# A change to a kernel

A Trainium2 kernel in Tile. Each change is traced through the code before it is run; then its result is given, and at the end why.

## The reference

~~~python
import numpy as np
import jax
import jax.numpy as jnp
def _softmax(x, axis=-1):
    return jax.nn.softmax(x, axis=axis)
def _gelu(x):
    return jax.nn.gelu(x, approximate=True)
def _silu(x):
    return jax.nn.silu(x)
def _sigmoid(x):
    return jax.nn.sigmoid(x)
def _layernorm(x, axis=-1, eps=1e-5):
    m = jnp.mean(x, axis=axis, keepdims=True)
    v = jnp.var(x, axis=axis, keepdims=True)
    return (x - m) / jnp.sqrt(v + eps)
def _scatter_add(tgt, idx, src, axis=0):
    return tgt.at[idx].add(src)
def _segment_sum(src, seg, n):
    return jax.ops.segment_sum(src, seg, n)
kernel_name = 'mk_adj_preln_d2_adj_256_83421f'
def setup_inputs(seed: int = 0):
    np.random.seed(seed)
    _w = jnp.asarray
    def _rec_inputs():
        import jax
        import jax.numpy as jnp
        _gk = jax.random.key(seed)
        x = -0.0005207 + 1.001 * jax.random.normal(jax.random.fold_in(_gk, 1), (8, 2048, 256), jnp.float32)
        _a = jax.random.bernoulli(jax.random.fold_in(_gk, 2), 0.015625, (2048, 2048))
        _a = jnp.logical_or(_a, jnp.swapaxes(_a, -1, -2))
        _a = jnp.logical_or(_a, jnp.eye(2048, dtype=bool))
        adj = _a.astype(jnp.int32)
        return x, adj
    x, adj = _rec_inputs()
    def _L0_gnn_setup():
        import jax, jax.numpy as jnp
        import numpy as np
        import math
        CHUNK = 256
        NUM_HEADS = 4
        EPS = 1e-05
        key = jax.random.key(seed)
        ks = jax.random.split(key, 12)
        B, N, F = (4, 2048, 256)
        x = jax.random.normal(ks[0], (B, N, F), dtype=jnp.float32)
        adj_matrix = jax.random.randint(ks[1], (N, N), 0, 2, dtype=jnp.int32)
        s = 1.0 / math.sqrt(F)
        Wq = jax.random.normal(ks[2], (F, F), dtype=jnp.float32) * s
        bq = jnp.zeros((F,), dtype=jnp.float32)
        Wk = jax.random.normal(ks[3], (F, F), dtype=jnp.float32) * s
        bk = jnp.zeros((F,), dtype=jnp.float32)
        Wv = jax.random.normal(ks[4], (F, F), dtype=jnp.float32) * s
        bv = jnp.zeros((F,), dtype=jnp.float32)
        Wo = jax.random.normal(ks[5], (F, F), dtype=jnp.float32) * s
        bo = jnp.zeros((F,), dtype=jnp.float32)
        gamma = jnp.ones((F,), dtype=jnp.float32)
        beta = jnp.zeros((F,), dtype=jnp.float32)
        return {'x': x, 'adj_matrix': adj_matrix, 'Wq': Wq, 'bq': bq, 'Wk': Wk, 'bk': bk, 'Wv': Wv, 'bv': bv, 'Wo': Wo, 'bo': bo, 'gamma': gamma, 'beta': beta}
    _L0_gnn_all = _L0_gnn_setup()
    _L0_gnn_in = {k: v for k, v in _L0_gnn_all.items() if k in ('Wq', 'bq', 'Wk', 'bk', 'Wv', 'bv', 'Wo', 'bo', 'gamma', 'beta', )}
    del _L0_gnn_all
    def _L1_gnn_setup():
        import jax, jax.numpy as jnp
        import numpy as np
        IN_DIM = 256
        OUT_DIM = 64
        NUM_HEADS = 4
        ALPHA = 0.2
        NEG_INF = -9000000000000000.0
        key = jax.random.key(seed)
        k1, k2, k3, k4 = jax.random.split(key, 4)
        B, N = (4, 2048)
        h = jax.random.normal(k1, (B, N, IN_DIM), dtype=jnp.float32)
        adj = jax.random.randint(k2, (N, N), 0, 2, dtype=jnp.int32)
        W = jax.random.normal(k3, (IN_DIM, NUM_HEADS * OUT_DIM), dtype=jnp.float32) * (1.0 / np.sqrt(IN_DIM))
        a = jax.random.normal(k4, (2 * OUT_DIM,), dtype=jnp.float32) * (1.0 / np.sqrt(2 * OUT_DIM))
        return {'h': h, 'adj': adj, 'W': W, 'a': a}
    _L1_gnn_all = _L1_gnn_setup()
    _L1_gnn_in = {k: v for k, v in _L1_gnn_all.items() if k in ('W', 'a', )}
    del _L1_gnn_all
    return {
        "x": x,
        "adj": adj,
        "L0_gnn_Wq": _L0_gnn_in["Wq"],
        "L0_gnn_bq": _L0_gnn_in["bq"],
        "L0_gnn_Wk": _L0_gnn_in["Wk"],
        "L0_gnn_bk": _L0_gnn_in["bk"],
        "L0_gnn_Wv": _L0_gnn_in["Wv"],
        "L0_gnn_bv": _L0_gnn_in["bv"],
        "L0_gnn_Wo": _L0_gnn_in["Wo"],
        "L0_gnn_bo": _L0_gnn_in["bo"],
        "L0_gnn_gamma": _L0_gnn_in["gamma"],
        "L0_gnn_beta": _L0_gnn_in["beta"],
        "L1_gnn_W": _L1_gnn_in["W"],
        "L1_gnn_a": _L1_gnn_in["a"],
    }
def reference(x, adj, L0_gnn_Wq, L0_gnn_bq, L0_gnn_Wk, L0_gnn_bk, L0_gnn_Wv, L0_gnn_bv, L0_gnn_Wo, L0_gnn_bo, L0_gnn_gamma, L0_gnn_beta, L1_gnn_W, L1_gnn_a):
    import jax
    import jax.numpy as jnp
    def _L0_gnn_ref(x, adj_matrix, Wq, bq, Wk, bk, Wv, bv, Wo, bo, gamma, beta):
        import jax, jax.numpy as jnp
        import numpy as np
        import math
        CHUNK = 256
        NUM_HEADS = 4
        EPS = 1e-05
        B, N, Fin = x.shape
        H = NUM_HEADS
        Dout = Wq.shape[0]
        Dh = Dout // H
        Nc = N // CHUNK
        q = (x @ Wq.T + bq).reshape(B, N, H, Dh).transpose(0, 2, 1, 3)
        k = (x @ Wk.T + bk).reshape(B, N, H, Dh).transpose(0, 2, 1, 3)
        v = (x @ Wv.T + bv).reshape(B, N, H, Dh).transpose(0, 2, 1, 3)
        kc = k.reshape(B, H, Nc, CHUNK, Dh)
        vc = v.reshape(B, H, Nc, CHUNK, Dh)
        scores = jnp.einsum('bhnd,bhjcd->bhnjc', q, kc) / jnp.sqrt(jnp.asarray(Dh, dtype=q.dtype))
        scores = jnp.clip(scores, -10.0, 10.0)
        mask = adj_matrix.reshape(N, Nc, CHUNK)[None, None]
        scores = jnp.where(mask == 0, jnp.asarray(-10.0, scores.dtype), scores)
        attn = jax.nn.softmax(scores, axis=-1)
        ctx = jnp.einsum('bhnjc,bhjcd->bhnd', attn, vc)
        ctx = ctx.transpose(0, 2, 1, 3).reshape(B, N, Dout)
        out = ctx @ Wo.T + bo
        out = out + x
        mu = jnp.mean(out, axis=-1, keepdims=True)
        var = jnp.mean(jnp.square(out - mu), axis=-1, keepdims=True)
        out = (out - mu) * jax.lax.rsqrt(var + EPS) * gamma + beta
        return out
    def _L1_gnn_ref(h, adj, W, a):
        import jax, jax.numpy as jnp
        import numpy as np
        IN_DIM = 256
        OUT_DIM = 64
        NUM_HEADS = 4
        ALPHA = 0.2
        NEG_INF = -9000000000000000.0
        B, N, _ = h.shape
        H, D = (NUM_HEADS, OUT_DIM)
        q = (h @ W).reshape(B, N, H, D)
        a_src, a_dst = (a[:D], a[D:])
        e_src = jnp.einsum('bnhd,d->bnh', q, a_src)
        e_dst = jnp.einsum('bnhd,d->bnh', q, a_dst)
        e = e_src[:, :, None, :] + e_dst[:, None, :, :]
        e = jnp.where(e >= 0, e, ALPHA * e)
        mask = (adj > 0)[None, :, :, None]
        e = jnp.where(mask, e, NEG_INF)
        attn = jax.nn.softmax(e, axis=2)
        h_prime = jnp.einsum('bijh,bjhd->bihd', attn, q)
        return jax.nn.elu(h_prime.reshape(B, N, H * D))
    h = jnp.maximum(_layernorm(x, axis=-1), 0.0)
    x = x + _L0_gnn_ref(h, adj, L0_gnn_Wq, L0_gnn_bq, L0_gnn_Wk, L0_gnn_bk, L0_gnn_Wv, L0_gnn_bv, L0_gnn_Wo, L0_gnn_bo, L0_gnn_gamma, L0_gnn_beta)
    h = jnp.maximum(_layernorm(x, axis=-1), 0.0)
    x = x + _L1_gnn_ref(h, adj, L1_gnn_W, L1_gnn_a)
    return x
_drawn_inputs = setup_inputs
def setup_inputs(seed=0):
    import zlib
    import numpy as np
    out = dict(_drawn_inputs(seed))
    spreads = {'L0_gnn_bq': (0.0, 0.8),
     'L0_gnn_bk': (0.0, 0.8),
     'L0_gnn_bv': (0.0, 0.1),
     'L0_gnn_bo': (0.0, 0.401),
     'L0_gnn_gamma': (1.0, 0.2),
     'L0_gnn_beta': (0.0, 0.1)}
    factors = {'L1_gnn_a': 4.396}
    for name, (base, spread) in spreads.items():
        noise = np.random.default_rng([zlib.crc32(name.encode()), seed]).standard_normal(out[name].shape)
        drawn = base * np.exp(spread * noise) if base else spread * noise
        out[name] = jnp.asarray(drawn.astype(out[name].dtype))
    for name, factor in factors.items():
        out[name] = (out[name] * factor).astype(out[name].dtype)
    return out
~~~

## The kernel

This version passes the check below. Parts that the changes do not touch are left out, as marked.

~~~python
from contextlib import ExitStack
import concourse.bass as bass
import concourse.tile as tile
from concourse import mybir
from concourse.masks import make_identity
from concourse._compat import with_exitstack
F32 = mybir.dt.float32
BF16 = mybir.dt.bfloat16
I32 = mybir.dt.int32
FP8 = mybir.dt.float8e5
AF = mybir.ActivationFunctionType
ALU = mybir.AluOpType
PSUM = bass.MemoryType.PSUM
P = 128
# ... lines 15 to 19 left out
def bcast(ap, axis, n):
    ap = ap.unsqueeze(axis)
    shape = list(ap.shape)
    shape[axis] = n
    return ap.broadcast_to(shape)
def mean_rstd(nc, small, mv, n, tag):
    rstd = small.tile([P, n], F32, tag=tag, name=tag)
    nc.vector.tensor_scalar(rstd, mv[:, :, 1], EPS, None, ALU.add)
    nc.scalar.activation(rstd, rstd, AF.Sqrt)
    nc.vector.reciprocal(rstd, rstd)
    return rstd
def row_stats(nc, small, mv, row):
    st = small.tile([P, 6], F32, tag="st", name="st")
    nc.vector.bn_stats(st, row)
    nc.vector.bn_aggr(mv, st)
@with_exitstack
def layers(
    ctx, tc, x, adj, Wq, bq, Wk, bk, Wv, bv, Wo, bo, gamma, beta, W, a, x1, out, ident, dram, verdict
):
    nc = tc.nc
    B, N, F = x.shape
    H = 4
    DH = F // H
    QB = 512
    HALF = 2 * QB
    NQB = N // QB
    NKT = N // P
    NCH = N // 256
    NT = QB // P
    FC = F // P
    const = ctx.enter_context(tc.tile_pool(name="const_l", bufs=1))
    big = ctx.enter_context(tc.tile_pool(name="big", bufs=2))
    small = ctx.enter_context(tc.tile_pool(name="small", bufs=2))
    ctx.enter_context(tc.manual_schedule())
    first_layer = ctx.enter_context(ExitStack())
    weights_of = first_layer.enter_context(tc.tile_pool(name="first_e", bufs=10))
    psum = first_layer.enter_context(tc.tile_pool(name="first_psum", bufs=1, space=PSUM))
    rest = []
    def pair(dtype=F32):
        n = QB if dtype == F32 else 2 * QB
        return psum.tile([P, 2, n], dtype, tag="big", name="big", bufs=3)
# ... lines 61 to 67 stand in the diff
        xb = big.tile([P, NT, F], F32, tag="x", name="x", bufs=3)
        queue.dma_start(xb, rows[blk * QB : (blk + 1) * QB, :].rearrange("(t p) f -> p t f", p=P))
        return xb
    def ahead(rows, queue):
        coming = load(rows, 0, queue)
        for blk in range(NQB):
            xb = coming
            if blk + 1 < NQB:
                coming = load(rows, blk + 1, queue)
            yield xb
    power = const.tile([P, 1], F32, tag="power", name="power")
    nc.vector.memset(power, -0.5)
    def norms():
        rstd = small.tile([P, NKT], F32, tag="rstd", name="rstd", bufs=3)
        off = small.tile([P, NKT], F32, tag="off", name="off", bufs=3)
        return rstd, off
    def roots(mv, rstd, off, of):
        nc.gpsimd.tensor_scalar(rstd[:, of], mv[:, of, 1], EPS, None, ALU.add)
        nc.gpsimd.tensor_tensor(rstd[:, of], rstd[:, of], power.broadcast_to([P, of.stop - of.start]), ALU.pow)
        nc.gpsimd.tensor_scalar(off[:, of], mv[:, of, 0], -1.0, None, ALU.mult)
        nc.gpsimd.tensor_tensor(off[:, of], off[:, of], rstd[:, of], ALU.mult)
    def normal(xb, blk, two, norm):
        rstd, off = norm
        hs = []
        for t in (2 * two, 2 * two + 1):
            n = blk * NT + t
            h = big.tile([P, F], F32, tag="h", name="h", bufs=3)
            nc.scalar.activation(
                h, xb[:, t, :], AF.Relu, scale=rstd[:, n : n + 1], bias=off[:, n : n + 1]
            )
            hs.append(h)
        return hs
    def narrow(to, lhsT, rhs, start, stop):
        for j in range(0, P, 32):
            nc.tensor.matmul(to[j : j + 32], lhsT[:, j : j + 32], rhs, start=start, stop=stop)
    def flip(to, tile):
        nc.tensor.transpose(to, tile, ident)
    def turn(hs, two, hT):
        ps = aux().rearrange("p (t c r) -> p c t r", t=2, c=FC)
        for u in range(2):
            for c in range(FC):
                flip(ps[:, c, u, :], hs[u][:, c * P : (c + 1) * P])
        nc.scalar.copy(
            hT[:, :, two * 256 : (two + 1) * 256].rearrange("p c (t r) -> p c t r", t=2), ps
        )
    def block_turned(xb, blk, norm, hT):
        hs = normal(xb, blk, 0, norm)
        yield True
        turn(hs, 0, hT)
        hs = normal(xb, blk, 1, norm)
        yield
        turn(hs, 1, hT)
        yield
    def sides(rhs, two, hT):
        ps = aux().rearrange("p (t f) -> p t f", t=2)
        for u in range(2):
            t = 2 * two + u
            for ic in range(FC):
                narrow(
                    ps[:, u, :],
                    hT[:, ic, t * P : (t + 1) * P],
# ... lines 129 to 133 left out
    aside = []
    quiet = []
    here = [-3]
    def later(k=1):
        n = here[0]
        while here[0] < n + k:
            yield False
# ... lines 141 to 148 left out
    def advance(all_of=True, mask_first=False):
        moved = all_of and tick()
        for steps_of in sorted(aside, key=lambda steps_of: mask_first and steps_of is not all_limits):
            got = next(steps_of, aside)
            if got is aside:
                aside.remove(steps_of)
            moved = moved or got is not False
            if got is None:
                if here[0] < 0:
                    aside.append(aside.pop(aside.index(steps_of)))
                break
        return moved
    def drain(until=lambda: False):
        while not until() and advance():
            pass
    limit = const.tile([P, NQB, NKT, QB], FP8, tag="limit", name="limit")
    below = const.tile([P, NQB, 2 * NT], I32, tag="below", name="below")
    made = []
    identb = const.tile([P, P], BF16, tag="identb", name="identb")
# ... lines 168 to 172 left out
    def limits():
        parts = [(qb, t, half) for qb in range(NQB) for t in range(NT) for half in range(2)]
        def fetch(k):
            qb, t, half = parts[k]
# ... lines 177 to 180 left out
        def cast(k):
            m = masks[:, k % 2, :]
            nc.scalar.copy(m, raws[k])
            qb, t, half = parts[k]
# ... lines 185 to 192 left out
        for k, (qb, t, half) in enumerate(parts):
# ... lines 194 to 213 left out
    def block(b, blk, xb, turned, qs, ks, vs):
        def due(*slots):
            return b == 0 or here[0] >= first_of(b) + slots[blk]
        while not due(*TURN):
            yield False
        hT = big.tile([P, FC, QB], F32, tag="hT", name="hT", bufs=1)
# ... lines 220 to 258 left out
    def batch(b):
        qkv[b] = ([], [], [])
        rstd, off = norm_of[b] = norms()
        mv = small.tile([P, NKT, 2], F32, tag="mv", name="mv", bufs=1)
        ready, turned = [], []
# ... lines 264 to 267 left out
        def statistics():
            for blk in range(NQB):
# ... lines 270 to 275 left out
                xb = load(x[b], blk)
# ... lines 277 to 284 left out
        for blk in range(NQB):
# ... lines 286 to 332 left out
        ps = aux()[:, :F]
# ... lines 334 to 339 left out
    def scores(qb, kt, hp, qs, ks):
        ps = pair()
# ... lines 342 to 350 left out
        e = weights_of.tile([P, 2, QB], F32, tag="E", name="E")
        nc.vector.scalar_tensor_tensor(
            e, ps, -0.5, bcast(limit[:, qb, kt, :], 1, 2), ALU.max, ALU.min
        )
        return e
    def exponential(e):
        nc.scalar.activation(e, e, AF.Exp, scale=0.25 * EDGE)
    def weigh(kt, part, es, vs, both, first):
        for h in range(H):
            mine = slice(h * DH + 32 * part, h * DH + 32 * part + 32)
            nc.tensor.matmul(
                both[part][32 * h : 32 * h + 32, :],
                vs[kt // NT][:, kt % NT, mine],
# ... lines 364 to 372 left out
    def divide(sums):
        s = big.tile([P, QB], F32, tag="s", name="s", bufs=1)
        nc.scalar.copy(s, sums)
        got = small.tile([P, 16], F32, tag="sum", name="sum")
        nc.sync.dma_start(got, s[0:P:32, :].rearrange("h (j i) -> h j i", i=16))
        return got
    def spread(got):
        nc.vector.reciprocal(got, got)
        held = dram.tile([H, QB], F32, tag="inv", name="inv", bufs=3)
        nc.sync.dma_start(held.rearrange("h (j i) -> (h j) i", i=16), got)
        r = big.tile([P, QB], F32, tag="r", name="r", bufs=1)
        for h in range(H):
            nc.sync.dma_start(r[32 * h : 32 * h + 32, :], held[h, :].partition_broadcast(32))
        return r
    def accumulate(acc, both, r, first):
        to = acc if first else heads_tile("c", "c")
        for part in range(2):
            nc.vector.tensor_tensor(to[:, part, :], both[part], r, ALU.mult)
        if not first:
            nc.gpsimd.tensor_tensor(acc, acc, to, ALU.add)
    def finish(b, qb, acc):
        rstd, off = norm_of[b]
        xb = load(x[b], qb)
        n = here[0]
        while here[0] < n + 1:
            yield False
        yield True
        o = big.tile([P, NT, F], F32, tag="o", name="o")
        for t in range(NT):
            i = qb * NT + t
            nc.scalar.activation(
                o[:, t, :], xb[:, t, :], AF.Relu, scale=rstd[:, i : i + 1], bias=off[:, i : i + 1]
            )
        nc.gpsimd.tensor_tensor(o, o, bcast(brow["o"], 1, NT), ALU.add)
        yield True
        while here[0] < n + 3:
            yield False
        mv = small.tile([P, NT, 2], F32, tag="mv2", name="mv2")
        for two in range(NT // 2):
            ps = aux().rearrange("p (t f) -> p t f", t=2)
            for u in range(2):
                t = 2 * two + u
                for part in range(2):
                    narrow(
                        ps[:, u, :],
                        acc[:, part, t * P : (t + 1) * P],
                        wT["o"][:, part, :],
                        start=(part == 0),
                        stop=(part == 1),
                    )
            mine = o[:, 2 * two : 2 * two + 2, :]
            nc.vector.tensor_tensor(mine, mine, ps, ALU.add)
        yield
        for t in range(NT):
            row_stats(nc, small, mv[:, t, :], o[:, t, :])
        rstd2 = small.tile([P, NT], F32, tag="rstd2", name="rstd2")
        off2 = small.tile([P, NT], F32, tag="off2", name="off2")
        roots(mv, rstd2, off2, slice(0, NT))
        yield from later()
        for t in range(NT):
            nc.scalar.activation(
                o[:, t, :], o[:, t, :], AF.Identity,
                scale=rstd2[:, t : t + 1], bias=off2[:, t : t + 1],
            )
        for k in range(3):
            if k == 1:
                xb = load(x[b], qb)
            yield from later()
            more = (bcast(brow["gamma"], 1, NT), bcast(brow["beta"], 1, NT), xb)[k]
            nc.gpsimd.tensor_tensor(o, o, more, ALU.add if k else ALU.mult)
        nc.gpsimd.dma_start(
            x1[b][qb * QB : (qb + 1) * QB, :].rearrange("(t p) f -> p t f", p=P), o
        )
# ... lines 446 to 456 stand in the diff
        a_sb = big.tile([P, 4, DH], F32, tag="h", name="a", bufs=3)[:, :2, :]
        nc.sync.dma_start(a_sb, a.rearrange("(s d) -> s d", s=2).partition_broadcast(P))
        yield True
        wa = const.tile([P, FC, 32], F32, tag="wa", name="wa")
        nc.gpsimd.memset(wa, 0.0)
        for ic in range(FC):
            for s in range(2):
                prod = big.tile([P, H, DH], F32, tag="h", name="prod", bufs=3)
                nc.gpsimd.tensor_tensor(
                    prod, w[:, ic, :].rearrange("p (h d) -> p h d", h=H), bcast(a_sb[:, s, :], 1, H), ALU.mult
                )
                yield from later(2)
                nc.vector.tensor_reduce(
                    wa[:, ic, H * s : H * s + H], prod, mybir.AxisListType.X, ALU.add
                )
        shared["w"], shared["wa"] = w, wa
    def sources(held, h, **place):
        es = []
        for half in range(2):
            e = big.tile([P, HALF], F32, name="es", **place)
            nc.sync.dma_start(
                e,
                held[h, 2 * half : 2 * half + 2, :, :]
                .rearrange("b c p -> (b c p)")
                .partition_broadcast(P),
# ... lines 482 to 501 stand in the diff
                    nc.tensor.matmul(
                        ps[32 * c : 32 * c + 32, :],
                        wa[:, ic, :],
                        hT[:, ic, c * P : (c + 1) * P],
                        start=(ic == 0),
                        stop=(ic == FC - 1),
                    )
            nc.scalar.copy(er[:, blk, :], ps)
            hTs.append(hT)
            yield
        ends = small.tile([P, 2], F32, tag="ends", name="ends")
        nc.vector.tensor_reduce(ends[:, 0:1], er, mybir.AxisListType.XY, ALU.max)
        nc.vector.tensor_reduce(ends[:, 1:2], er, mybir.AxisListType.XY, ALU.min)
        held = dram.tile([2 * H, NQB, NT, P], F32, tag=f"er{b}", name=f"er{b}")
        for c in range(NT):
# ... lines 517 to 529 stand in the diff
        nc.vector.tensor_reduce(top, each[:, 0, : 2 * H, :], mybir.AxisListType.X, ALU.max)
        nc.vector.tensor_reduce(low, each[:, 1, : 2 * H, :], mybir.AxisListType.X, ALU.min)
        off_s = small.tile([P, H], F32, tag="off_s", name="off_s")
        nc.scalar.activation(off_s, top[:, :H], AF.Copy, scale=-0.8)
        off_d = small.tile([P, H], F32, tag="off_d", name="off_d")
        nc.scalar.activation(off_d, top[:, H:], AF.Copy, scale=-1.0)
        nc.gpsimd.tensor_tensor(spans[:, b, :], top, low, ALU.subtract)
        nc.gpsimd.tensor_tensor(least[:, b, :], top[:, :H], low[:, H:], ALU.add)
        yield True
        ps = aux().rearrange("p (b k) -> p b k", k=P)
        for blk in range(NQB):
            flip(ps[:, blk, :], er[:, blk, :])
        ed = ps.rearrange("p b (c k) -> p (b c) k", k=32)[:, :, H : 2 * H]
        far = small.tile([P, NKT, H], F32, tag="far", name="far")
        nc.vector.scalar_tensor_tensor(far, ed, -0.8, bcast(off_s, 1, NKT), ALU.mult, ALU.add)
        logs = small.tile([P, NKT // 2, 2, H], F32, tag="logs", name="logs", bufs=1)
        nc.vector.tensor_tensor(
            logs.rearrange("p n s h -> p (n s) h"), ed, bcast(off_d, 1, NKT), ALU.add
        )
        yield
        quot = small.tile([P, NKT // 2, H], F32, tag="quot", name="quot")
        nc.gpsimd.tensor_tensor(quot, logs[:, :, 0, :], logs[:, :, 1, :], ALU.subtract)
        nc.scalar.activation(far, far, AF.Exp)
        share = small.tile([P, NKT // 2, 2, H], F32, tag="share", name="share")
        nc.scalar.activation(share, logs, AF.Exp)
        yield True
        nc.scalar.activation(quot, quot, AF.Exp)
        yield True
        if b == 0:
            following[0] = sources(held, 0, tag="q", bufs=4)
        while b == 0 and here[0] < (B - 1) * NQB * NCH + 3 * NCH + 4:
# ... lines 561 to 570 stand in the diff
                    ps.rearrange("p t (h d) -> p (t h) d", h=H),
                    bcast(flat[:, n : n + 2, :].rearrange("p t h -> p (t h)"), 2, DH),
                    ALU.mult,
# ... lines 574 to 582 stand in the diff
        for two in range(NKT // 2):
            mine = limit[:, qb, 2 * two : 2 * two + 2, :]
            nc.scalar.activation(mine, mine, AF.Relu, scale=2.0 * FULL, saturate=False)
            yield True
    def last_batch():
        yield from batch(B - 1)
        yield from sources_of(W, a)
        yield from preparation(0)
    steps = [(b, qb, c) for b in range(B) for qb in range(NQB) for c in range(NCH)]
    aside += [first_batch, all_limits]
    for _ in range(6):
        advance()
    aside.append(bias())
    accs = {}
    def prepared(step):
        b, qb, c = step
        drain(lambda: qb in made and b in qkv and len(qkv[b][1]) > c // 2 and len(qkv[b][0]) > qb)
        qs, ks, _ = qkv[b]
        tiles = [[scores(qb, 2 * c + k, hp, qs, ks) for hp in range(2)] for k in range(2)]
        for e in tiles[0]:
            exponential(e)
        yield tiles
        for e in tiles[1]:
            exponential(e)
        added = []
        for hp in range(2):
            both = heads_tile("add", "add")
            nc.gpsimd.tensor_tensor(both, tiles[0][hp], tiles[1][hp], ALU.add)
            added.append(both)
        yield added
    weights = {}
    for n in range(-2, len(steps)):
        here[0] = n
        if n >= 0:
            b, qb, c = steps[n]
            if n == 0:
                aside.sort(key=lambda steps_of: steps_of is all_limits)
            b1 = 1 if n == 1 else b + 2 if (qb, c) == (NQB - 1, NCH - 2) else B
            if b1 < B:
                aside.append(batch(b1) if b1 + 1 < B else last_batch())
            if b == B - 1 and c == NCH - 2:
                aside.append(fill(qb))
            drain(lambda: len(qkv[b][2]) > c // 2)
            both = banks("both")
            def contexts(k):
                for part in range(2):
                    weigh(2 * c + k, part, weights[n][0][k], qkv[b][2], both, k == 0)
            contexts(0)
        if n < NQB * NCH or qb == NQB - 1 or qb == 0 and c < NCH // 2:
            advance(n < 0)
        coming = prepared(steps[n + 2]) if n + 2 < len(steps) else iter(())
        weights[n + 2] = [next(coming, None)]
        inside = -1 <= n < len(steps) - 1
        if inside:
            sums = pair()[:, 0, :]
            add_up(weights[n + 1][1], sums)
            got = divide(sums)
        weights[n + 2].append(next(coming, None))
        if n >= 0:
            contexts(1)
            if c == 0:
                accs[qb] = heads_tile("acc", "acc")
            accumulate(accs[qb], both, r, c == 0)
            weights.pop(n)
            if c == NCH - 1:
                quiet.append(finish(b, qb, accs[qb]))
        if inside:
            r = spread(got)
        advance(mask_first=0 <= n < NCH)
    inverse_most = const.tile([P, 4 * B], F32, tag="most", name="most")
    def nears(near, es, h, off_s):
        for half in range(2):
            nc.scalar.activation(
# ... lines 656 to 668 stand in the diff
            own = slice(h * DH + 32 * part, h * DH + 32 * part + 32)
            for blk in range(NQB):
                nc.tensor.matmul(
                    acc[part][32 * blk : 32 * blk + 32, :],
                    qn[jt // NT][:, jt % NT, own],
                    e[:, blk, :],
                    start=(jt == 0),
                    stop=(jt == NKT - 1),
                )
    def add_up_rows(jt, blocks, for_sums, den, first, last):
        for blk in range(NQB):
            nc.tensor.matmul(
                den[32 * blk : 32 * blk + 32, :],
                for_sums[:, jt, :],
                blocks[blk],
# ... lines 684 to 762 stand in the diff
        weigh_rows(jt, h, now, qn, acc)
        m = jt // 2
# ... lines 765 to 777 stand in the diff
                    ts[half], ts[half], now[:, 2 * half : 2 * half + 2, :], ALU.add
                )
            due.append((s + LAG, jt, [ts[blk // 2][:, blk % 2, :] for blk in range(NQB)]))
        if jt == NKT - 1:
# ... lines 782 to 799 stand in the diff
    nc.vector.tensor_reduce(worst[:, 0:1], spans, mybir.AxisListType.XY, ALU.max)
    nc.vector.tensor_reduce(worst[:, 1:2], least, mybir.AxisListType.XY, ALU.min)
    nc.vector.tensor_reduce(worst[:, 2:3], inverse_most, mybir.AxisListType.X, ALU.max)
    lowest = small.tile([P, 1], I32, tag="lowest", name="lowest", bufs=1)
    nc.vector.tensor_reduce(lowest, below, mybir.AxisListType.XY, ALU.min)
    nc.vector.tensor_copy(worst[:, 3:4], lowest)
    for k, (bound, op) in enumerate(
        ((60.0, ALU.is_gt), (-12.0, ALU.is_lt), (1e26, ALU.is_gt), (0.0, ALU.is_lt))
    ):
        nc.vector.tensor_scalar(bad[:, k : k + 1], worst[:, k : k + 1], bound, None, op)
    ps = aux()
    nc.tensor.matmul(ps[:1, :4], ones[:, 0:1], bad, start=True, stop=True)
    total = small.tile([1, 1], F32, tag="total", name="total", bufs=1)
    nc.vector.tensor_reduce(total, ps[:1, :4], mybir.AxisListType.X, ALU.add)
    nc.vector.tensor_scalar(verdict, total, 0.0, None, ALU.is_gt)
@with_exitstack
def gat_layer(ctx, tc, x1, adj, W, a, out, ident):
    nc = tc.nc
    B, N, F = out.shape
    H = 4
    D = F // H
    BLK = 512
    NB = N // BLK
    NT = BLK // P
    NI = N // P
    FC = F // P
    const = ctx.enter_context(tc.tile_pool(name="a_const", bufs=1))
    rows = ctx.enter_context(tc.tile_pool(name="a_rows", bufs=5))
    wide = ctx.enter_context(tc.tile_pool(name="a_wide", bufs=3))
    work = ctx.enter_context(tc.tile_pool(name="a_work", bufs=2))
    small = ctx.enter_context(tc.tile_pool(name="a_small", bufs=4))
# ... lines 831 to 833 left out
    def load_x(b, blk):
        xb = rows.tile([P, NT, F], F32, tag="x", name="x")
        nc.sync.dma_start(
            xb, x1[b][blk * BLK : (blk + 1) * BLK, :].rearrange("(t p) f -> p t f", p=P)
        )
        return xb
    first = [load_x(0, blk) for blk in range(NB)]
    w_sb = const.tile([P, FC, F], F32, tag="w", name="w")
    nc.sync.dma_start(w_sb, W.rearrange("(c p) f -> p c f", p=P))
    a_src = const.tile([P, 2], F32, tag="a_src", name="a_src")
    nc.vector.memset(a_src, 0.0)
    a_col = const.tile([P, 1], F32, tag="a_col", name="a_col")
    for hh in range(2):
        own = slice(hh * D, (hh + 1) * D)
        nc.sync.dma_start(a_src[own, hh : hh + 1], a[:D].unsqueeze(1))
        nc.sync.dma_start(a_col[own, :], a[D:].unsqueeze(1))
    a_dst = const.tile([P, P], F32, tag="a_dst", name="a_dst")
    nc.vector.tensor_copy(a_dst, a_col.broadcast_to([P, P]))
    mask = []
    for i in range(NI):
        raw = wide.tile([P, N], I32, tag="wide", name="adj_in")
        nc.sync.dma_start(raw, adj[i * P : (i + 1) * P, :])
        m = const.tile([P, N], BF16, tag=f"mask{i}", name=f"mask{i}")
        nc.vector.tensor_scalar(m, raw, 0.0, GONE, ALU.is_le, ALU.mult)
        mask.append(m)
    def pj():
        return ps_pj.tile([P, 1024], F32, tag="pj", name="pj")
    def project(xb):
        mv = small.tile([P, NT, 2], F32, tag="mv", name="mv", bufs=2)
        for t in range(NT):
            row_stats(nc, small, mv[:, t, :], xb[:, t, :])
        rstd = mean_rstd(nc, small, mv, NT, "rstd")
        ps = pj().rearrange("p (c f) -> p c f", c=2)
        for t in range(NT):
            h = work.tile([P, F], F32, tag="h", name="h")
            nc.vector.tensor_scalar(h, xb[:, t, :], mv[:, t, 0:1], 0.0, ALU.subtract, ALU.max)
            nc.scalar.activation(h, h, AF.Copy, scale=rstd[:, t : t + 1])
# ... lines 871 to 874 left out
        hT = work.tile([P, FC, BLK], F32, tag="hT", name="hT", bufs=1)
        nc.scalar.copy(hT, ps)
        ps = pj().rearrange("p (t f) -> p t f", t=NT)
        for t in range(NT):
            for ic in range(FC):
                nc.tensor.matmul(
                    ps[:, t, :],
                    hT[:, ic, t * P : (t + 1) * P],
# ... lines 883 to 886 left out
        qn = rows.tile([P, NT, F], F32, tag="qn", name="qn", bufs=7)
        nc.vector.tensor_copy(qn, ps)
        ps = pj().rearrange("p (c f) -> p c f", c=2)
        for oc in range(FC):
            for ic in range(FC):
                nc.tensor.matmul(
                    ps[:, oc, :],
                    w_sb[:, ic, oc * P : (oc + 1) * P],
                    hT[:, ic, :],
# ... lines 896 to 900 left out
        ps = pj()[:, : NT * H].rearrange("p (t h) -> p t h", h=H)
# ... lines 902 to 917 left out
        for two in range(NB // 2):
# ... lines 919 to 943 left out
    def exponentials(e, top):
        den = small.tile([P, 1], F32, tag="den", name="den")
        nc.scalar.activation(e, e, AF.Exp, bias=top, accum_out=den)
        return den
    def turn(e):
        eT = []
        for half in range(2):
            ps = ps_big.tile([P, 8, P], F32, tag="eT", name="eT_ps")
            for k in range(8):
                j = half * 8 + k
                nc.tensor.transpose(ps[:, k, :], e[:, j * P : (j + 1) * P], ident)
            t = wide.tile([P, 8, P], F32, tag="eT", name="eT")
            nc.scalar.copy(t, ps)
            eT.append(t)
        return eT
    def weigh(h, eT, blocks):
        ps = ps_o.tile([P, D], F32, tag="o", name="o_ps")
# ... lines 961 to 969 left out
    def finish(b, h, i, ps, den, blocks):
# ... lines 971 to 979 left out
        xb = blocks[i // NT][0]
        mine = xb[:, i % NT, h * D : (h + 1) * D]
# ... lines 982 to 990 left out
    for b in range(B):
        eds = {0: destinations(0, blocks)}
        e, top = attend(*steps[0], *eds[0], blocks)
        den = exponentials(e, top)
        weighed = None
        following = []
        for n, (h, i) in enumerate(steps):
# ... lines 998 to 1010 left out
            e, den = e1, den1
# ... lines 1012 to 1020 left out
):
    nc = tc.nc
    B, N, F = x.shape
    const = ctx.enter_context(tc.tile_pool(name="const", bufs=1))
    dram = ctx.enter_context(tc.tile_pool(name="dram", bufs=1, space=bass.MemoryType.DRAM))
    ident = const.tile([P, P], F32, tag="ident", name="ident")
    make_identity(nc, ident)
    x1 = [dram.tile([N, F], F32, tag=f"x1_{b}", name=f"x1_{b}") for b in range(B)]
# ... lines 1029 to 1039 left out
def kernel(**inputs):
# ... lines 1041 to 1047 left out
    for name in _INS:
        v = _np.ascontiguousarray(inputs[name])
        arrays[f"in_{name}_dram"] = v
        args.append(
            nc.dram_tensor(
# ... lines 1053 to 1055 left out
    for i, (shape, dtype) in enumerate(_OUTS):
        dt = _mybir.dt.from_np(_np.dtype(dtype))
        args.append(nc.dram_tensor(f"out_{i}_dram", shape, dt, kind="ExternalOutput").ap())
# ... lines 1059 to 1063 left out
~~~

## The check

Each version is built for the chip and then run in the instruction-level simulator with its race detector on. The run must end, and the outputs must be finite and agree with the reference within bounds. A version can fail by a data race, a semaphore race, a deadlock, NaN or inf, wrong values, a read of memory that it has not written, or a refusal by the build. The simulator fills memory that was never written with NaN and refuses most reads of bytes that still belong to an earlier tile. Tile gives a tile its slot at its first write; tiles of one tag take their slots in the order in which the code first writes them, while other ready work may be reordered; a deadlock over slots is found when the kernel is built. The race detector takes semaphore waits and drains, with what follows from them, as order. Queue order serves between TensorE's matmuls and transposes, except in the row-tile case below; on another engine it does not order a compute instruction's write after an earlier compute instruction's read, whatever the distance. It also counts as data races, when nothing orders them, two engines on one PSUM bank and 32-partition quadrant, reads included; two matmuls from different row tiles of one tiling mode into one bank and quadrant; and two Pool instructions in which different Q7 cores both read or both write the same 16 partitions, the cores being counted from each operand's start partition. A wait on an engine's compute instruction covers its earlier compute instructions. Most reads of SBUF or PSUM bytes last written under another tensor's name are refused, padding included.

## Change 1, to the kernel above

~~~diff
--- before.py
+++ after.py
@@ -61,7 +61,7 @@
     def banks(name):
         return [psum.tile([P, QB], F32, tag=f"both{k}", name=name) for k in range(2)]
     def aux(dtype=F32):
-        return rest[0][:, 1, :] if rest else pair(dtype)[:, 0, :]
+        return rest[0] if rest else pair(dtype)[:, 0, :]
     def heads_tile(name, tag, bufs=2):
         return big.tile([P, 2, QB], F32, tag=tag, name=name, bufs=bufs)
     def load(rows, blk, queue=nc.sync):
@@ -446,11 +446,15 @@
         yield from later()
         for t in range(NT):
             row_stats(nc, small, moments[:, b, qb * NT + t, :], o[:, t, :])
+        yield from later()
+        roots(moments[:, b], *norm_at(b), slice(qb * NT, (qb + 1) * NT))
         yield True
     shared, following, near = {}, {}, []
     moments = const.tile([P, B, NKT, 2], F32, tag="moments", name="moments")
     least = const.tile([P, B, H], F32, tag="least", name="least")
     spans = const.tile([P, B, 2 * H], F32, tag="spans", name="spans")
+    def norm_at(b):
+        return moments[:, b, :, 1], moments[:, b, :, 0]
     def sources_of(W, a):
         w = const.tile([P, FC, F], F32, tag="wq", name="w")
         nc.sync.dma_start(w, W.rearrange("(c p) f -> p c f", p=P))
@@ -482,20 +486,38 @@
             )
             es.append(e)
         return es
+    at = [0]
+    EVEN = (26, 28, 36, 42, 50, 52, 58, 60), (82, 87, 96, 98, 103, 110, 112, 120)
+    PACE = {
+        0: EVEN,
+        1: ((1, 3, 9, 11, 17, 19, 25, 27), [40 + 3 * i for i in range(8)]),
+        2: ((45, 48, 51, 54, 57, 60, 63, 66), EVEN[1]),
+    }
     def preparation(b):
         w, wa = shared["w"], shared["wa"]
-        rstd, off = norms()
-        roots(moments[:, b], rstd, off, slice(0, NKT))
-        norm = rstd, off
-        yield True
+        TURNS, SIDES = PACE.get(b, EVEN)
+        def pace(n):
+            while b and at[0] < max(b - 2, 0) * H * NKT + n:
+                yield False
+        norm = norm_at(b)
         er = const.tile([P, NQB, P], F32, tag="wv", name="er")
         hTs = []
         for blk, xb in enumerate(ahead(x1[b], nc.sync if b else nc.gpsimd)):
             if blk == 0:
-                yield from later(0 if b else 2)
+                if b == 0:
+                    yield from later(2)
                 yield True
             hT = big.tile([P, FC, QB], F32, tag="kv", name="hT1", bufs=12)
-            yield from block_turned(xb, blk, norm, hT)
+            if b == 0:
+                yield from block_turned(xb, blk, norm, hT)
+            for two in range(NT // 2 if b else 0):
+                yield from pace(TURNS[2 * blk + two] - 2)
+                hs = normal(xb, blk, two, norm)
+                yield two == 0
+                yield from pace(TURNS[2 * blk + two])
+                turn(hs, two, hT)
+                yield
+            yield from pace(TURNS[2 * blk + 1] + 2)
             ps = aux()[:, :P]
             for ic in range(FC):
                 for c in range(NT):
@@ -517,13 +539,14 @@
             nc.sync.dma_start(held[:, :, c, :], er[32 * c : 32 * c + 2 * H, :, :])
         bounds = dram.tile([P, 2], F32, tag=f"ends{b}", name=f"ends{b}")
         nc.sync.dma_start(bounds, ends)
-        yield from later()
+        yield from pace(TURNS[-1] + 6) if b else later()
         gm = big.tile([P, P, 2], F32, tag="h", name="gm", bufs=3)
         nc.sync.dma_start(
             gm.rearrange("p k s -> p (k s)"), bounds.rearrange("k s -> (k s)").partition_broadcast(P)
         )
         for _ in range(3):
             yield True
+        yield from pace(TURNS[-1] + 10)
         top = small.tile([P, 2 * H], F32, tag="top", name="top")
         low = small.tile([P, 2 * H], F32, tag="bottom", name="bottom")
         each = gm.rearrange("p (c k) s -> p s k c", k=32)
@@ -561,10 +584,14 @@
             yield False
         qn = []
         flat = share.rearrange("p n s h -> p (n s) h")
+        shared[b] = qn, held, off_s, far, quot, flat
         for blk in range(NQB):
             q = big.tile([P, NT, F], F32, tag="kv", name="qn", bufs=12)
             for two in range(2):
+                yield from pace(SIDES[2 * blk + two])
                 ps = sides(w, two, hTs[blk])
+                if b:
+                    yield
                 n = blk * NT + 2 * two
                 nc.vector.tensor_tensor(
                     q[:, 2 * two : 2 * two + 2, :].rearrange("p t (h d) -> p (t h) d", h=H),
@@ -574,9 +601,7 @@
                 )
                 if two == 1:
                     qn.append(q)
-                if blk == NQB - 1 and two == 1:
-                    shared[b] = qn, held, off_s, far, quot, flat
-                yield
+                yield True if b else None
     def fill(qb):
         while here[0] < (B - 1) * NQB * NCH + qb * NCH + NCH - 1:
             yield False
@@ -656,13 +681,11 @@
                 near[:, 2 * half : 2 * half + 2, :].rearrange("p b q -> p (b q)"),
                 es[half], AF.Exp, scale=0.8, bias=off_s[:, h : h + 1],
             )
-    def clipped(jt, h, near, far, edge):
+    def clipped(jt, h, near, far):
         e = second_e.tile([P, NQB, QB], F32, tag="e", name="e")
-        for of in (slice(0, 2), slice(2, 4)) if edge else (slice(0, 4),):
-            nc.vector.scalar_tensor_tensor(
-                e[:, of, :], near[:, of, :], far[:, jt, h : h + 1], limit[:, of, jt, :],
-                ALU.max, ALU.min,
-            )
+        nc.vector.scalar_tensor_tensor(
+            e, near, far[:, jt, h : h + 1], limit[:, :, jt, :], ALU.max, ALU.min
+        )
         return e
     def weigh_rows(jt, h, e, qn, acc):
         for part in range(2):
@@ -684,79 +707,114 @@
                 start=first,
                 stop=last,
             )
-    def column(to, h):
-        return to[:, h * DH : (h + 1) * DH].rearrange("(n p) d -> p n d", p=P)
+    dens = const.tile([P, 2, 32], F32, tag="identb", name="dens")
+    nc.gpsimd.memset(dens, 1.0)
+    def columns(rows, to, h):
+        for blk in range(NQB):
+            yield (
+                rows[32 * blk : 32 * blk + 32, :, :],
+                to[blk * QB : (blk + 1) * QB, h * DH : (h + 1) * DH].rearrange("(j r) d -> r j d", r=32),
+            )
+    ENDS = (13, 13, 21, 22, 23, 24)
+    LAST = (8, 9, 10, 11, 12, 13)
     def ending(k, cT, dT):
         b, h = passes[k]
+        def due(n):
+            times = ENDS if k + 2 < len(passes) else LAST
+            while k + 1 < len(passes) and at[0] < (k + 1) * NKT + times[n]:
+                yield False
+        for blk in range(NQB):
+            nc.sync.dma_start(
+                dens[32 * blk : 32 * blk + NKT, 0, :],
+                dT[32 * blk : 32 * blk + 1, :].rearrange("o (j r) -> o j r", r=32),
+            )
+        yield True
+        yield from due(0)
+        nc.vector.transpose(dens[:, 1, :], dens[:, 0, :])
+        r = dens[:, 1, :NKT]
+        nc.vector.reciprocal(r, r)
+        nc.vector.tensor_reduce(inverse_most[:, k : k + 1], r, mybir.AxisListType.X, ALU.max)
+        yield from due(1)
+        z = big.tile([P, NKT, 2, 32], F32, tag="c", name="z")
+        for part in range(2):
+            nc.vector.transpose(
+                z[:, :, part, :], cT[:, part, :].rearrange("p (j r) -> p j r", r=32)
+            )
+        yield True
         xs = big.tile([P, NKT, DH], F32, tag="acc", name="xh")
-        nc.sync.dma_start(xs, column(x1[b], h))
-        yield True
-        ps = aux().rearrange("p (c k) -> p c k", c=NT)
-        for c in range(NT):
-            flip(ps[:, c, :], dT[:, c * P : (c + 1) * P])
-        r = small.tile([P, NT, NQB], F32, tag="inverse", name="inverse")
-        nc.vector.reciprocal(r, ps.rearrange("p c (b k) -> p c b k", k=32)[:, :, :, 0])
-        nc.vector.tensor_reduce(
-            inverse_most[:, k : k + 1], r.rearrange("p c b -> p (c b)"), mybir.AxisListType.X, ALU.max
-        )
-        yield
-        z = big.tile([P, NQB, NT, DH], F32, tag="c", name="z")
-        for part in range(2):
-            ps = aux().rearrange("p (t f) -> p t f", t=NT)
-            for t in range(NT):
-                flip(ps[:, t, :], cT[:, part, t * P : (t + 1) * P])
-            nc.vector.tensor_tensor(
-                z[:, :, :, 32 * part : 32 * part + 32].rearrange("p b t d -> p t b d"),
-                ps.rearrange("p t (b d) -> p t b d", d=32),
-                bcast(r, 3, 32),
-                ALU.mult,
-            )
-            yield
-        low = big.tile([P, NQB, NT, DH], F32, tag="c", name="low")
+        for mine, theirs in columns(xs, x1[b], h):
+            nc.sync.dma_start(mine, theirs)
+        low = big.tile([P, NKT, DH], F32, tag="c", name="low")
+        parts = []
         for half in range(2):
-            of = slice(2 * half, 2 * half + 2)
-            xh = xs[:, half * (NKT // 2) : (half + 1) * (NKT // 2), :].rearrange("p n d -> p (n d)")
-            zh, lh = (i[:, of, :, :].rearrange("p b t d -> p (b t d)") for i in (z, low))
+            of = slice(half * (NKT // 2), (half + 1) * (NKT // 2))
+            xh, lh = (i[:, of, :].rearrange("p n d -> p (n d)") for i in (xs, low))
+            zh = z[:, of, :, :].rearrange("p n s d -> p (n s d)")
+            parts.append((xh, zh, lh))
+            yield from due(2 + half)
+            for n in range(of.start, of.stop):
+                nc.scalar.activation(z[:, n, :, :], z[:, n, :, :], AF.Copy, scale=r[:, n : n + 1])
             nc.scalar.activation(lh, zh, AF.Relu, scale=-1.0)
             nc.scalar.activation(lh, lh, AF.Exp, scale=-1.0)
             nc.scalar.activation(zh, zh, AF.Relu)
             nc.scalar.activation(xh, xh, AF.Copy, bias=-1.0)
             yield True
+        for half, (xh, zh, lh) in enumerate(parts):
+            yield from due(4 + half)
             nc.gpsimd.tensor_tensor(zh, zh, lh, ALU.add)
             nc.gpsimd.tensor_tensor(xh, xh, zh, ALU.add)
             yield True
-        nc.sync.dma_start(column(out[b], h), xs)
+        for mine, theirs in columns(xs, out[b], h):
+            nc.sync.dma_start(theirs, mine)
     LAG = 2
     SINGLE = (3, NKT // 2 - 1)
     first_layer.close()
     second_e = ctx.enter_context(tc.tile_pool(name="second_e", bufs=5))
     psum = ctx.enter_context(tc.tile_pool(name="second_psum", bufs=1, space=PSUM))
     near = psum.tile([P, NQB, QB], F32, tag="near", name="near")
-    rest.append(psum.tile([P, 2, QB], F32, tag="rest", name="rest"))
+    rest.append(psum.tile([P, QB], F32, tag="rest", name="rest"))
+    den = psum.tile([P, QB], F32, tag="den", name="den")
     passes = [(b, h) for b in range(B) for h in range(H)]
     rounds = [(k, jt) for k in range(len(passes)) for jt in range(NKT)]
-    drain(lambda: 0 in shared)
+    drain(lambda: 0 in shared and len(shared[0][0]) == NQB)
     def begun(k, jt):
         b, h = passes[k]
         if jt == 0:
             nears(near, following.pop(k), h, shared[b][2])
-        return clipped(jt, h, near, shared[b][3], jt in (0, NKT - 1))
+        return clipped(jt, h, near, shared[b][3])
+    def scaled(k, jt, e):
+        b, h = passes[k]
+        ts = []
+        for half in range(2):
+            t = heads_tile("t", "q", 4)
+            nc.scalar.activation(
+                t, e[:, 2 * half : 2 * half + 2, :], AF.Copy,
+                scale=shared[b][4][:, jt // 2, h : h + 1],
+            )
+            ts.append(t)
+        return ts
     ready = [begun(*rounds[0]), begun(*rounds[1])]
-    due, ts, acc, den, before = [], None, None, None, None
+    due, acc = [], None
+    ts = scaled(0, 0, ready[0])
     for s, (k, jt) in enumerate(rounds):
         here[0] = len(steps) + s // 4
+        at[0] = s
         b, h = passes[k]
         qn, held, off_s, far, quot, share = shared[b]
         if s + 2 < len(rounds):
             ready.append(begun(*rounds[s + 2]))
         now = ready.pop(0)
-        if jt == 0:
-            acc = banks("acc1")
+        if jt == 1:
             for_sums = big.tile([P, NKT, 32], F32, tag="sr"[k % 2], name="for_sums", bufs=1)
             nc.scalar.copy(for_sums, bcast(share[:, :, h], 2, 32))
-            if h == 0 and b + 1 < B:
-                aside.append(preparation(b + 1))
-        if jt == (2 if k % 4 < 3 else 8) and k + 1 < len(passes):
+        if jt == 0:
+            drain(lambda: len(qn) == NQB)
+            acc = banks("acc1")
+            if k == 0:
+                aside.append(preparation(1))
+        if (k, jt) == (2, 6) or jt == 6 and h == 1 and 0 < b < B - 2:
+            aside.append(preparation(b + 2))
+        if jt == 2 and k + 1 < len(passes):
             b1, h1 = passes[k + 1]
             drain(lambda: b1 in shared)
             following[k + 1] = sources(shared[b1][1], h1, tag="add")
@@ -765,13 +823,8 @@
         if m in SINGLE:
             due.append((s, jt, [now[:, blk, :] for blk in range(NQB)]))
         elif jt % 2 == 0:
-            ts = []
-            for half in range(2):
-                t = heads_tile("t", "q", 4)
-                nc.scalar.activation(
-                    t, now[:, 2 * half : 2 * half + 2, :], AF.Copy, scale=quot[:, m, h : h + 1]
-                )
-                ts.append(t)
+            if jt:
+                ts = scaled(k, jt, now)
         else:
             for half in range(2):
                 nc.gpsimd.tensor_tensor(
@@ -782,18 +835,17 @@
             cT = big.tile([P, 2, QB], F32, tag="hT", name="cT", bufs=1)
             for part in range(2):
                 nc.scalar.copy(cT[:, part, :], acc[part])
+            if k + 1 < len(passes):
+                ts = scaled(k + 1, 0, ready[0])
         for entry in [entry for entry in due if entry[0] <= s]:
             due.remove(entry)
             _, j, blocks = entry
-            if j == 1:
-                den = rest[0][:, 0, :]
             add_up_rows(j, blocks, for_sums, den, j == 1, j == NKT - 1)
         if jt == NKT - 1:
             dT = const.tile([P, QB], F32, tag="wk", name="dT")
             nc.scalar.copy(dT, den)
             aside.insert(0, ending(k, cT, dT))
-        if jt != NKT - 3:
-            advance()
+        advance()
     drain()
     bad = small.tile([P, 4], F32, tag="bad", name="bad", bufs=1)
     worst = small.tile([P, 4], F32, tag="worst", name="worst", bufs=1)
~~~

### Trace

1. The hunks, in order (B=8, NQB=4, NKT=16; s = 16k + jt, 512 rounds).
- `aux` returns all of `rest[0]`.
- `finish` runs `roots` in place on `moments`; `norm_at` names those columns.
- `preparation` gains `pace`, its own `normal`/`turn` loop for b>0, paced `gm` and `top`.
- `shared[b]` is set before `qn` fills; a `yield` separates `sides` from the read of `ps`.
- `clipped` is always one instruction over `near`.
- `dens` takes tag "identb"; `ending` uses VectorE transposes, tags "c", "acc".
- PSUM: `rest` one bank, `den` one bank.
- Main loop: `scaled` (tag "q"), `for_sums` at jt 1, earlier preparations, `advance()` every round.

2. `roots` in place. `rstd` is `moments[:, b, :, 1]`, `off` is column 0. Column 1 becomes var+EPS, then its power −0.5; column 0 becomes −mean, then −mean·rstd. Each source is read before it is replaced, and each `qb` slice is converted once. All operands start at partition 0, so each Q7 core keeps its 16 partitions. The latest `finish(7, 3)` needs about ten values of `here`, near s=40; `preparation(7)` begins at s=5·64+22=342. Batch 0 was finished long before `last_batch`.

3. PSUM total: `near` 4, `rest` 1, `den` 1, `both0`, `both1` 2, which makes 8 banks. In `den`, `j == 1` starts each quadrant at jt 3; at jt 15 the entries for j=13 and then j=15 run, and `nc.scalar.copy(dT, den)` follows. `for_sums` is written at jt 1, two rounds before that first read.

4. Can `rest[0]` be overwritten across the new `if b: yield`? That yield gives None, so `advance` breaks. The next `advance` runs `tick()`, the endings (which no longer call `aux`), then the older preparation, which reads `ps` before the younger one can `turn`. `finish` calls `aux` at `here` = n+3, around s=8; the first `sides` with b>0 comes at s≥40. The body of `tick` is left out. Every other `aux` user reads its result before yielding, so the bank holds.

5. Are the names ready in time? Preparations start at s=0 (b=1), s=38 (b=2), and at h=1, jt=6 of b=1..5 (3..7); all seven exist. Preparation 1: last turn 27, `gm` 33, `top` 37, `shared[1]` near 41, first needed at s=50. Its `sides` run 41, 43, 46 … 61, last product at 62, `qn` needed at 64. Preparation 2: `top` at 76, needed at 114; last `sides` 120, needed at 128. Preparation 3 has base 64: `top` 134, needed 178; last `sides` 184, needed 192. No lookup in `shared` misses.

6. Tag "kv", 12 slots. In batch b≥1, by offset: start with `qn(b)` 4 plus `hT(b+1)` 4 = 8. New q at 19 (9), hT freed 23 (8), younger hT 26 (9), q 33 (10), freed 34 (9), hT 36 (10), q 40 (11), freed 46 (10), q 49 (11), hT 50 (12), `qn(b)` tiles freed 51 and 55 (10), hT freed 56 (9), hT 58 (10), `qn(b)` tiles freed 59 and 63 (8). Batch 0: 8 by s=27, q 42, freed 43, hT 45, q 47, freed 49 (9), a `qn(0)` tile freed 51, q and hT 53 (10), an hT and a `qn(0)` tile freed 55 (8), q 59, a `qn(0)` tile freed 59, hT 60 (9), freed 61. The peak equals 12 and never passes it; a None from the older preparation only delays the younger hT.

7. Smaller tags. `off_s`, `far`, `quot`, `share` have 2 slots: batch b+2 writes them from offset 64b+70, and batch b's last reads fall by 64b+63. `er` (one slot) of preparation 2 is written near 50, after preparation 1's flips near 38. Tag "x": two tiles of `ahead` plus one of `finish` fill the 3 slots. Tag "h": `gm` at 33–37 precedes `normal` at 44. Tag "q": at jt 15 the pair from jt 12 is still due and `scaled(k + 1, 0, ready[0])` adds two, 4 of 4; the jt 10 pair was read at 13. After the pop, `ready[0]` is round s+1, which is (k+1, 0), and jt 15 is in `SINGLE`, so the replaced `ts` is not touched.

8. `dens`: 2·32·4 = 256 bytes, equal to 128·2 of `identb`. The memset writes every byte under the new name. It stands after the first-layer loop; the readers of `identb` are left out, and no printed second-layer line names it. The DMA takes one partition's 512 values to 16 partitions × 32: `dens[32blk+j, 0, r]` is the sum for query 512blk+32j+r. The source's partition comes from dim 0 only, later steps stay in the row. The Trainium skill, "VectorE: DVE Perf Modes", states that this engine transposes 32×32 blocks independently, SBUF to SBUF. So `dens[32blk+r, 1, j]` holds that sum; columns 16–31 carry the 1.0 fill and `r` excludes them.

9. Layout of `z`. `cT[32blk+d, part, 32j+r]` transposes to `z[32blk+r, j, part, d]`, both views [128, 16, 32]. The scale `r[:, n : n + 1]` is the inverse sum of the same query. `columns` maps row 512blk+32j+r to `xs[32blk+r, j, :]`, and `(s d)` gives the 64 head columns in order. The result is x − 1 + relu(z) + exp(−relu(−z)), which is x + elu(z). Four blocks cover all 2048 rows. Whether the builder accepts three-dimensional views for this transpose, the Trainium skill does not say.

10. Endings in time, by offset from 16(k+1). Ending k: transposes at 13, `xs` 14, scaling 21 and 22, adds 23 and 24, store 25. `cT` (one slot) is rewritten at 15, after 13. The next DMA into `dens[:, 0]` comes at 15, the next transpose into `dens[:, 1]` at 29, after the reads of `r` at 22. The next `z` is at 29, when both "c" slots are free. Endings sit first in `aside` and never yield None, so each moves every round.

11. The tail. Ending 29 scales at s=501, 502 and adds at 503, 504. Ending 30 uses `LAST`: `dens` transpose at 504, later than 502; `z` at 505, after the last add of ending 29; `xs` at 506 in the second "acc" slot; store at 510. Its read of `cT` at 505 precedes the rewrite at 511. Ending 31 runs unpaced in `drain()`. All 32 columns of `inverse_most` are written.

12. `clipped` now always takes the four-bank form with one PSUM input, `near`. The Trainium skill, "PSUM — Partial Sum Buffer", allows VectorE one tensor input from PSUM; `limit` is in SBUF and `far` is a pointer scalar. ScalarE's writes in `nears` touch the same tile, so Tile orders them. Added SBUF space is nil: `z` is 4096 bytes, as before.

13. Weighing. No printed line leads to a fault. The riskiest new access is the read of `ps` in `rest[0]` one round after `sides`; it is closed by `if got is None: … break` in `advance` and the order of `aside`. The "kv" count is exact at 12. What remains is a possible refusal of the new transpose views and unseen readers of `identb`. The forecast is a pass.

Verdict before the run: it passes the check (chance of passing: 77 in 100).

### Result

The version passed the check.

## Why change 1 passed

A near version produced NaN or inf:

~~~text
output 0 (8, 2048, 256): relative error nan (under 2e-2 is asked for); farthest at (7, 0, 128): nan for -0.08115796744823456; 131072 of 4194304 elements are not finite
~~~

From that version to this one:

~~~diff
--- before.py
+++ after.py
@@ -488,5 +488,5 @@
         return es
     at = [0]
-    EVEN = (26, 28, 36, 42, 50, 52, 58, 60), (82, 87, 92, 97, 102, 108, 113, 119)
+    EVEN = (26, 28, 36, 42, 50, 52, 58, 60), (82, 87, 96, 98, 103, 110, 112, 120)
     PACE = {
         0: EVEN,
@@ -591,4 +591,6 @@
                 yield from pace(SIDES[2 * blk + two])
                 ps = sides(w, two, hTs[blk])
+                if b:
+                    yield
                 n = blk * NT + 2 * two
                 nc.vector.tensor_tensor(
@@ -600,5 +602,5 @@
                 if two == 1:
                     qn.append(q)
-                yield
+                yield True if b else None
     def fill(qb):
         while here[0] < (B - 1) * NQB * NCH + qb * NCH + NCH - 1:
@@ -714,9 +716,11 @@
                 to[blk * QB : (blk + 1) * QB, h * DH : (h + 1) * DH].rearrange("(j r) d -> r j d", r=32),
             )
-    ENDS = (13, 13, 18, 20, 22, 23)
+    ENDS = (13, 13, 21, 22, 23, 24)
+    LAST = (8, 9, 10, 11, 12, 13)
     def ending(k, cT, dT):
         b, h = passes[k]
         def due(n):
-            while k + 1 < len(passes) and at[0] < (k + 1) * NKT + n:
+            times = ENDS if k + 2 < len(passes) else LAST
+            while k + 1 < len(passes) and at[0] < (k + 1) * NKT + times[n]:
                 yield False
         for blk in range(NQB):
@@ -726,10 +730,10 @@
             )
         yield True
-        yield from due(ENDS[0])
+        yield from due(0)
         nc.vector.transpose(dens[:, 1, :], dens[:, 0, :])
         r = dens[:, 1, :NKT]
         nc.vector.reciprocal(r, r)
         nc.vector.tensor_reduce(inverse_most[:, k : k + 1], r, mybir.AxisListType.X, ALU.max)
-        yield from due(ENDS[1])
+        yield from due(1)
         z = big.tile([P, NKT, 2, 32], F32, tag="c", name="z")
         for part in range(2):
@@ -748,5 +752,5 @@
             zh = z[:, of, :, :].rearrange("p n s d -> p (n s d)")
             parts.append((xh, zh, lh))
-            yield from due(ENDS[2 + half])
+            yield from due(2 + half)
             for n in range(of.start, of.stop):
                 nc.scalar.activation(z[:, n, :, :], z[:, n, :, :], AF.Copy, scale=r[:, n : n + 1])
@@ -757,5 +761,5 @@
             yield True
         for half, (xh, zh, lh) in enumerate(parts):
-            yield from due(ENDS[4 + half])
+            yield from due(4 + half)
             nc.gpsimd.tensor_tensor(zh, zh, lh, ALU.add)
             nc.gpsimd.tensor_tensor(xh, xh, zh, ALU.add)
~~~

The weakest place is the pacing of `ending` at the tail. `at[0] = s` stops at 511 (512 rounds). `due` yields False until `at[0]` reaches its deadline, and `drain()` stops once `advance()` moves nothing. An ending with a deadline above 511 is therefore dropped silently, and its store is never issued. This rule comes from the code. Ending 31 is exempt through `k + 1 < len(passes)`; ending 30 is not.

The line that keeps it right is `times = ENDS if k + 2 < len(passes) else LAST`. For k=30 the base is 496, so the deadlines are 504 to 509 and the store into `out[b]` is issued at 510.

The near version had no `LAST`. With `ENDS = (13, 13, 18, 20, 22, 23)`, ending 30 passed its first two deadlines at 509, then waited in `due(ENDS[2 + half])` for 514, which never comes. Pass 30 is batch 7, head 2, columns 128 to 191. Those 2048 × 64 = 131072 elements were never stored and kept the simulator's NaN fill. The message gives that count and the place (7, 0, 128). The present `ENDS` without `LAST` would wait for 517 (not run). The simulator pass settles nothing about the chip.

The trace in hindsight. Step 11 decided it: it ran ending 30 under `LAST` to its store at 510, inside the last round, 511. It never stated that bound, and step 13 named the read of `ps` as the riskiest access rather than this tail. Steps 2 and 4 rested on the left-out `tick` for the times of `finish`; step 8 rested on the unseen readers of `identb`. The result settles the open doubts for the build and the simulator: the three-dimensional views for `nc.vector.transpose` are accepted, reusing tag "identb" for `dens` is safe, and 12 slots of "kv" suffice.

To carry over. When a change paces a generator on a loop counter, compute every deadline for the last passes and compare it with the counter's final value. Where the closing drain stops once nothing moves, an unreachable deadline drops the remaining instructions, the output store included, without any error at build time.
